# Pool-engine schedule in the fast path: splitting the mean update, and regrouping and pacing the record gathers

A Trainium2 kernel in raw Bass, reviewed for correctness before it was run.

## The reference

~~~python
import numpy as np
import jax
import jax.numpy as jnp
def _softmax(x, axis=-1):
    return jax.nn.softmax(x, axis=axis)
def _gelu(x):
    return jax.nn.gelu(x, approximate=True)
def _silu(x):
    return jax.nn.silu(x)
def _sigmoid(x):
    return jax.nn.sigmoid(x)
def _layernorm(x, axis=-1, eps=1e-05):
    m = jnp.mean(x, axis=axis, keepdims=True)
    v = jnp.var(x, axis=axis, keepdims=True)
    return (x - m) / jnp.sqrt(v + eps)
def _scatter_add(tgt, idx, src, axis=0):
    return tgt.at[idx].add(src)
def _segment_sum(src, seg, n):
    return jax.ops.segment_sum(src, seg, n)
kernel_name = 'mk_adj_preln_d2_adj_r2_2c888b'
def setup_inputs(seed: int=0):
    np.random.seed(seed)
    _w = jnp.asarray
    def _rec_inputs():
        import jax
        import jax.numpy as jnp
        _gk = jax.random.key(seed)
        x = -0.001003 + 1 * jax.random.normal(jax.random.fold_in(_gk, 1), (6144, 128), jnp.float32)
        _a = jax.random.bernoulli(jax.random.fold_in(_gk, 2), 0.000325521, (6144, 6144))
        adj = _a.astype(jnp.int32)
        return (x, adj)
    x, adj = _rec_inputs()
    def _L0_gnn_setup():
        import jax, jax.numpy as jnp
        import numpy as np
        M = 6144
        N = 6144
        D = 128
        TEMPERATURE = 0.07
        NEG_PAD = jnp.float32(-2 ** 32 + 1)
        key = jax.random.key(seed)
        k1, k2, k3, k4 = jax.random.split(key, 4)
        xx_anchor = jax.random.normal(k1, (M, D), dtype=jnp.float32)
        inp = jax.random.normal(k2, (N, D), dtype=jnp.float32)
        adj = (jax.random.uniform(k3, (M, N)) < 0.002).astype(jnp.int32)
        limit = jnp.sqrt(6.0 / (D + D)).astype(jnp.float32)
        weight = jax.random.uniform(k4, (D, D), minval=-limit, maxval=limit, dtype=jnp.float32)
        return {'xx_anchor': xx_anchor, 'input': inp, 'adj': adj, 'weight': weight}
    _L0_gnn_all = _L0_gnn_setup()
    _L0_gnn_in = {k: v for k, v in _L0_gnn_all.items() if k in ('input', 'weight')}
    del _L0_gnn_all
    def _L1_gnn_setup():
        import jax, jax.numpy as jnp
        import numpy as np
        N = 4096
        IN = 128
        OUT = 128
        THR = 0.0001
        ALPHA = 0.2
        NEG = -1000000000.0
        key = jax.random.key(seed)
        k1, k2, k3, k4 = jax.random.split(key, 4)
        inp = jax.random.normal(k1, (N, IN), jnp.float32)
        W = jax.random.normal(k2, (IN, OUT), jnp.float32) * (1.414 * np.sqrt(2.0 / (IN + OUT)))
        a = jax.random.normal(k3, (2 * OUT, 1), jnp.float32) * (1.414 * np.sqrt(2.0 / (2 * OUT + 1)))
        adj = jax.random.randint(k4, (N, N), 0, 2, jnp.int32)
        return {'input': inp, 'W': W, 'a': a, 'adj': adj, 'M': N}
    _L1_gnn_all = _L1_gnn_setup()
    _L1_gnn_in = {k: v for k, v in _L1_gnn_all.items() if k in ('W', 'a')}
    del _L1_gnn_all
    return {'x': x, 'adj': adj, 'L0_gnn_input': _L0_gnn_in['input'], 'L0_gnn_weight': _L0_gnn_in['weight'], 'L1_gnn_W': _L1_gnn_in['W'], 'L1_gnn_a': _L1_gnn_in['a']}
def reference(x, adj, L0_gnn_input, L0_gnn_weight, L1_gnn_W, L1_gnn_a):
    import jax
    import jax.numpy as jnp
    def _L0_gnn_ref(xx_anchor, input, adj, weight):
        import jax, jax.numpy as jnp
        import numpy as np
        M = 6144
        N = 6144
        D = 128
        TEMPERATURE = 0.07
        NEG_PAD = jnp.float32(-2 ** 32 + 1)
        anchor_adj = jnp.einsum('md,de,ne->mn', xx_anchor, weight, input)
        scores = jnp.where(adj > 0, anchor_adj, NEG_PAD)
        atten = jax.nn.softmax(scores / TEMPERATURE, axis=1)
        return atten @ input
    def _L1_gnn_ref(input, W, a, adj, M):
        import jax, jax.numpy as jnp
        import numpy as np
        N = 4096
        IN = 128
        OUT = 128
        THR = 0.0001
        ALPHA = 0.2
        NEG = -1000000000.0
        h = input @ W
        a_src = a[:OUT, 0]
        a_dst = a[OUT:, 0]
        e = jax.nn.leaky_relu((h[:M] @ a_src)[:, None] + (h @ a_dst)[None, :], negative_slope=ALPHA)
        valid = (adj[:M] > 0) & (h.sum(axis=1) != 0)[None, :]
        att = jax.nn.softmax(jnp.where(valid, e, NEG), axis=1)
        att = jnp.where(valid, att, 0.0)
        L = valid.sum(axis=1).astype(h.dtype)
        top = att.max(axis=1)
        attention = jnp.where(att >= THR, att, 0.0) * L[:, None]
        attention = jnp.where((top > THR)[:, None], attention, 0.0)
        h_prime = attention @ h
        return jax.nn.elu(h[:M] + h_prime)
    h = jnp.maximum(_layernorm(x, axis=-1), 0.0)
    x = x + _L0_gnn_ref(h, L0_gnn_input, adj, L0_gnn_weight)
    h = jnp.maximum(_layernorm(x, axis=-1), 0.0)
    x = x + _L1_gnn_ref(h, L1_gnn_W, L1_gnn_a, adj, 6144)
    return x
_drawn_inputs = setup_inputs
def setup_inputs(seed=0):
    import zlib
    import numpy as np
    out = dict(_drawn_inputs(seed))
    spreads = {}
    factors = {}
    for name, (base, spread) in spreads.items():
        noise = np.random.default_rng([zlib.crc32(name.encode()), seed]).standard_normal(out[name].shape)
        drawn = base * np.exp(spread * noise) if base else spread * noise
        out[name] = jnp.asarray(drawn.astype(out[name].dtype))
    for name, factor in factors.items():
        out[name] = (out[name] * factor).astype(out[name].dtype)
    return out
~~~

## The kernel before

This version passed the check below.

Parts that the change does not touch are left out, as marked.

~~~python
import concourse.bass as bass
from concourse import mybir
import itertools
from contextlib import ExitStack
F32 = mybir.dt.float32
BF16 = mybir.dt.bfloat16
I32 = mybir.dt.int32
U32 = mybir.dt.uint32
U8 = mybir.dt.uint8
F8 = mybir.dt.float8e4
ALU = mybir.AluOpType
ACT = mybir.ActivationFunctionType
AX = mybir.AxisListType.X
P = 128
EPS = 1e-5
TEMPERATURE = 0.07
NEG_PAD = float(-2 ** 32 + 1)
NEG = -1000000000.0
THR = 0.0001
ALPHA = 0.2
RSQRT_SEED = float(0x5F3759DF)
LIMIT = 0
# ... lines 23 to 44 left out
def dense_path(nc, x, adj, inp, w0, w1, a, out):
    N, D = x.shape
    T = N // P
    C = 512
    NC = N // C
    Q = C // P
# ... lines 51 to 54 left out
    with ExitStack() as ctx:
        def sb(name, shape, dt=F32):
            return ctx.enter_context(nc.sbuf_tensor("d_" + name, shape, dt))
        def sem(name):
            return ctx.enter_context(nc.semaphore("d_" + name))
        x_all = sb("x_all", [P, T, D])
        key_in = sb("key_in", [P, D])
        values = sb("values", [P, T, D])
# ... lines 63 to 94 left out
        def pb(name):
            return ctx.enter_context(nc.psum_tensor("d_" + name, [P, C], F32))
# ... lines 97 to 103 left out
        with nc.Block() as block:
            @block.sync
            def _(sp):
                sp.dma_start(x_all[:], x_v).then_inc(loaded, 16)
                sp.dma_start(values[:], inp_v).then_inc(loaded, 16)
                sp.dma_start(w_sb[:, 0, :], w0).then_inc(loaded, 16)
# ... lines 110 to 159 left out
        def attention(layer):
# ... lines 161 to 170 left out
            with nc.Block() as block:
# ... lines 172 to 187 left out
                def _(dve):
                    link = Chain(dve, chain)
                    with dve.Fori(0, T) as t:
                        xt = x_all[:, t, :]
                        if layer == 0:
                            layer_norm_relu(link, xt).then_inc(hid_r, 1)
# ... lines 194 to 238 left out
                        else:
                            link(nc.vector.scalar_tensor_tensor(z[:], out_ps[:, 0:D], factor[:], values[:, t, :],
                                                                ALU.mult, ALU.add))
                            nc.vector.tensor_scalar(zneg[:], z[:], 0.0, None, ALU.min).then_inc(z_r, 1)
                            link(nc.vector.tensor_scalar(z[:], z[:], 0.0, -1.0, ALU.max, ALU.add))
                            dve.wait_ge(e_r, t + 1)
# ... lines 245 to 311 left out
        with nc.Block() as block:
            @block.vector
            def _(dve):
                link = Chain(dve, chain)
                with dve.Fori(0, T) as t:
                    layer_norm_relu(link, x_all[:, t, :]).then_inc(hid_r, 1)
                    dve.wait_ge(parts_r, t + 1)
                    link(nc.vector.tensor_scalar(col_valid[:, bass.ds(t * P, P)], out_ps[:, 0:P], 0.0, None,
# ... lines 320 to 330 left out
                    nc.tensor.matmul(tp_ps[1][:, 0:P], hid_t[:], w_sb[:, 1, :], start=True, stop=True)
                    nc.tensor.matmul(tp_ps[1][:, P:2 * P], w_sb[:, 1, :], hid_t[:], start=True,
                                     stop=True).then_inc(both_r, 1)
                    pe.wait_ge(both_kept, 2 * t + 2)
                    pe.wait_ge(valid_kept, t + 1)
                    nc.tensor.matmul(sm_ps[:, 0:P], a_dst_b[:], proj_t[:], start=True, stop=True)
                    nc.tensor.matmul(out_ps[:, 0:P], ones[:], proj_t[:], start=True, stop=True)
                    nc.tensor.matmul(sm_ps[:, 2 * P:2 * P + 1], proj_t[:], a_sb[:, 0:1], start=True,
                                     stop=True).then_inc(parts_r, 1)
            @block.scalar
            def _(act):
                with act.Fori(0, T) as t:
                    act.wait_ge(hid_turned, t + 1)
                    nc.scalar.copy(hid_t[:], tp_ps[0][:, 0:P]).then_inc(hid_kept, 1)
                    act.wait_ge(both_r, t + 1)
                    nc.scalar.copy(values[:, t, :], tp_ps[1][:, 0:P]).then_inc(both_kept, 1)
                    nc.scalar.copy(proj_t[:], tp_ps[1][:, P:2 * P]).then_inc(both_kept, 1)
                    act.wait_ge(parts_r, t + 1)
                    nc.scalar.copy(keys_t[:, bass.ds(t * P, P)], sm_ps[:, 0:P]).then_inc(parts_kept, 1)
                    nc.scalar.copy(src_all[:, bass.ds(t, 1)], sm_ps[:, 2 * P:2 * P + 1]).then_inc(parts_kept, 1)
                    act.wait_ge(parts_kept, 2 * t + 2)
        attention(1)
        stored = sem("stored")
        with nc.Block() as block:
            @block.sync
            def _(sp):
                sp.dma_start(out_v, x_all[:]).then_inc(stored, 16)
                sp.wait_ge(stored, 16)
def fast_path(nc, x, adj, inp, w0, w1, a, out, overflow):
    N, D = x.shape
    T = N // P
    B = 4
    SIZES = [B] * (T // B)
    PART = 16
    NB = len(SIZES)
    FROM = [sum(SIZES[:b]) for b in range(NB)]
    FOLD = 512
    BLOCKS = N // FOLD
    G = 3
    THIRD = N // G
    TB = THIRD // FOLD
    RING = 4
    QUARTERS = 4
    NKEY = QUARTERS * 8
    LEVELS = 3
    SLOTS = 16
    BG = B * G
    LW = 2 * SLOTS + 1
    LP = LW + 1
    FEW = 4
    REC = D + 3
    BIAS_E = 127
    FAR = 1e30
    KEY_BITS = 9
    SMALL = 448
    PIECES = 3
    RW = PIECES * SLOTS
    GAP = 512.0
    Q = 8
    NQ = T // Q
    QG = Q * G
    PK = 3 * PIECES + 1
    inp_v = inp.rearrange("(p t) d -> p t d", p=P)
    a_v = a.rearrange("(k d) o -> d (k o)", k=2)
    tables = [nc.dram_tensor(f"table{g}", [THIRD, REC], F32, kind="Internal").ap() for g in range(G)]
    def rows_of(tensor, b, start=0):
        t0, size = FROM[b] - start, SIZES[b]
        return tensor[t0 * P:(t0 + size) * P, :].rearrange("(p j) d -> p j d", j=size)
    def table_of(b):
        g = FROM[b] * P // THIRD
        return rows_of(tables[g], b, g * THIRD // P)
    def last_of(g):
        return max(b for b in range(NB) if FROM[b] * P < (g + 1) * THIRD)
    ctx = ExitStack()
    with ctx:
        def sb(name, shape, dt=F32):
            return ctx.enter_context(nc.sbuf_tensor(name, shape, dt))
        def sem(name):
            return ctx.enter_context(nc.semaphore(name))
        def bank(name):
            return ctx.enter_context(nc.psum_tensor(name, [P, 512], F32))
        x_all = sb("x_all", [P, T, D])
        E0 = sb("E0", [P, T, REC])
        arena = sb("arena", [P, 2 * T * REC])
        inp_sb = E0[:].rearrange("p t c -> p (t c)")[:, 0:T * D].rearrange("p (t d) -> p t d", d=D)
        ring = arena[:, 0:RING * THIRD].bitcast(I32).rearrange("p (r c) -> p r c", r=RING)
        sign = arena[:, RING * THIRD:RING * THIRD * 3 // 2].bitcast(BF16).rearrange("p (r c) -> p r c", r=RING)
        E = [E0[:]] + [arena[:, i * T * REC:(i + 1) * T * REC].rearrange("p (t c) -> p t c", c=REC) for i in range(2)]
        X_late = arena[:, T * REC:T * REC + BG * D].rearrange("p (e d) -> p e d", d=D)
        R_all = sb("R_all", [P, T * G, P], F8)
        RT_all = sb("RT_all", [P, T * G, P], F8)
        ohs_all = sb("ohs_all", [P, T * G, SLOTS], BF16)
        idx_all = sb("idx_all", [P, T * G], U32)
        idx_near = sb("idx_near", [P, T, G], U32)
        src_all = sb("src_all", [P, T])
        pen_all = sb("pen_all", [P, T, SLOTS], BF16)
        empty_all = sb("empty_all", [P, T])
        keys = sb("keys", [P, 2, B, QUARTERS, 8], I32)
        cand = sb("cand", [P, B, LEVELS, NKEY])
        lists = sb("lists", [P, B, SLOTS])
        lists3 = sb("lists3", [P, 2, B, G, LP], BF16)
# ... lines 432 to 449 left out
        X = sb("X", [P, 2, BG, D])
        mean_w = sb("mean_w", [P, B, D])
        g_r = sb("g_r", [P, B, D])
        g3 = sb("g3", [P, PIECES, B, D], BF16)
# ... lines 454 to 506 left out
        K = [bank("K0"), bank("K1")]
        SA, SB = bank("SA"), bank("SB")
# ... lines 509 to 520 left out
        ws_kept, mean_kept, inp_summed, empty_r, mean_added, RT_r = (sem(s) for s in (
            "ws_kept", "mean_kept", "inp_summed", "empty_r", "mean_added", "RT_r"))
        signed, folded, keys_used = sem("signed"), sem("folded"), sem("keys_used")
        deg_r, pref_r, R_r, lists_r, lists_kept = sem("deg_r"), sem("pref_r"), sem("R_r"), sem("lists_r"), sem("lists_kept")
        idx_r = sem("idx_r")
# ... lines 526 to 532 left out
        table_stored = [sem("table_stored0"), sem("table_stored1")]
        hx_r, hx_turned, hx_kept, g_made, g_high, g3_r = (sem(s) for s in (
            "hx_r", "hx_turned", "hx_kept", "g_made", "g_high", "g3_r"))
        over_r, over_sum = sem("over_r"), sem("over_sum")
        E_r = [[sem(f"E{g}_r{i}") for i in range(NQ)] for g in range(G)]
        h2_r = [sem("h2_r0"), sem("h2_r1")]
        take_r, rows2_r, cen2, ex2_r, pk_r, shares2_r, d2_r, exp2_e_r, RTp2_r, att2_r, z_r, e_r, out_r, out_stored = (
            sem(s) for s in ("take_r", "rows2_r", "cen2", "ex2_r", "pk_r", "shares2_r", "d2_r", "exp2_e_r", "RTp2_r",
                             "att2_r", "z_r", "e_r", "out_r", "out_stored"))
        def tiles(b):
            return bass.ds(FROM[b], SIZES[b])
        def edges(b):
            return bass.ds(FROM[b] * G, SIZES[b] * G)
        def wait(eng, s, value):
            if value > 0:
# ... lines 548 to 578 left out
        RPARTS = [sum((SIZES[k] * G + 3) // 4 for k in range(b)) for b in range(NB + 1)]
# ... lines 580 to 584 left out
        def halves(j):
            return [b for b in range(NB) if FROM[b] // B == j]
        def rows4(j):
            return bass.ds(j * B, B)
# ... lines 589 to 592 left out
        with nc.Block() as block:
            @block.sync
            def _(sp):
# ... lines 596 to 598 left out
                for n in range(NB):
                    for u in range(SIZES[n]):
                        for third in range(G):
                            load = (FROM[n] + u) * G + third
                            wait(sp, signed, load - RING + 1)
                            sp.dma_start(ring[:, load % RING, :],
                                         rows_of(adj, n)[:, u, third * THIRD:(third + 1) * THIRD]
                                         ).then_inc(adj_loaded[load % RING], 16)
                            if load == RING - 1:
# ... lines 608 to 610 left out
                                full = (NB - 2) * B
                                sp.dma_start(x_all[:, 0:full, :].rearrange("p (b j) d -> p b j d", j=B),
                                             x[0:full * P, :].rearrange("(b p j) d -> p b j d", p=P, j=B)
                                             ).then_inc(x_loaded, 16)
                                for b in (NB - 2, NB - 1):
                                    sp.dma_start(x_all[:, tiles(b), :], rows_of(x, b)).then_inc(x_loaded, 16)
                            if load == 2 * RING - 1:
                                sp.dma_start(inp_sb, inp_v).then_inc(inp_loaded, 16)
# ... lines 619 to 624 left out
                def own(j):
                    for b in halves(j):
                        at = FROM[b] - j * B
                        sp.dma_start(hs[:, j % 2, at:at + SIZES[b], :], table_of(b)).then_inc(h2_r[j % 2], 16)
                own(0)
                own(1)
                for j in range(T // B):
# ... lines 632 to 635 left out
                    for b in halves(j):
                        sp.dma_start(rows_of(out, b), x_all[:, tiles(b), :]).then_inc(out_stored, 16)
                sp.wait_ge(out_stored, 16 * NB)
            @block.gpsimd
            def _(pool):
                link = Chain(pool, pool_chain)
                pool.memset(half_c[:], -0.5)
                pool.memset(bits[:], 0.0)
                pool.memset(key_one[:], 0.0)
                link(pool.memset(key_add[:], 0.0))
                for b in range(BLOCKS):
                    last = pool.affine_select(out=bits[:, b, :], in_=bits[:, b, :], compare_op=ALU.not_equal,
                                       fill=float(FOLD // 2 << b), base=0, pattern=[[-1, P]], channel_multiplier=1)
                link(last)
                link(pool.memset(key_one[0:1, :], 1.0))
                link(pool.memset(key_one[32:33, :], 1.0))
                link(pool.memset(key_add[0:1, :], float(FOLD // 2 << BLOCKS)))
                pool.iota(key_add[32:33, :], pattern=[[1, FOLD]], base=-(FOLD // 2), channel_multiplier=0,
                          allow_small_or_imprecise_dtypes=True).then_inc(key_const, 1)
                pool.wait_ge(key_const, 1)
                pool.memset(ident[:], 0.0)
                pool.memset(tri_lt[:], 1.0)
                pool.memset(tri_le[:], 1.0)
                pool.memset(ones[:], 1.0)
                pool.memset(a_sb[:, 2:3], 1.0)
                pool.memset(cum[:, G, :], 0.0)
                pool.memset(hs[:], 0.0)
                pool.memset(step_of[:], 0.0)
                link(pool.memset(zero_c[:], 0.0))
                pool.affine_select(out=ident[:], in_=ident[:], compare_op=ALU.not_equal, fill=1.0, base=0,
                                   pattern=[[-1, P]], channel_multiplier=1)
                link(pool.affine_select(out=step_of[:], in_=step_of[:], compare_op=ALU.not_equal, fill=1.0, base=0,
                                        pattern=[[-1, P]], channel_multiplier=1))
                pool.affine_select(out=step_of[:], in_=step_of[:], compare_op=ALU.not_equal, fill=-1.0, base=1,
                                   pattern=[[-1, P]], channel_multiplier=1)
                pool.affine_select(out=tri_lt[:], in_=tri_lt[:], compare_op=ALU.is_gt, fill=0.0, base=0,
                                   pattern=[[1, P]], channel_multiplier=-1)
                pool.affine_select(out=tri_le[:], in_=tri_le[:], compare_op=ALU.is_ge, fill=0.0, base=0,
                                   pattern=[[1, P]], channel_multiplier=-1)
                pool.iota(iota_b[:], pattern=[[1, P]], base=0, channel_multiplier=0,
                          allow_small_or_imprecise_dtypes=True)
                pool.iota(slot_of[:], pattern=[[0, BG], [-1, SLOTS]], base=0, channel_multiplier=1,
                          allow_small_or_imprecise_dtypes=True).then_inc(pool_const, 1)
                pool.wait_ge(pool_const, 1)
                link.reset()
                def neighbours(b, first, last):
                    pool.wait_ge(idx_r, b + 1)
                    if b < NB - 1:
                        wait(pool, att_r, b - 1)
                    for e in range(first, last):
                        at = FROM[b] * G + e
                        pool.indirect_dma_start(
                            out=x_of(b)[:, e, :], out_offset=None, in_=inp,
                            in_offset=bass.IndirectOffsetOnAxis(ap=idx_all[:, at:at + 1], axis=0)
                        ).then_inc(X_r[b], 16)
                def mean(b):
                    if b == 0:
                        pool.wait_ge(mean_kept, 1)
                    pool.wait_ge(hx_r, b + 1)
                    pool.wait_ge(empty_r, b + 1)
                    size = SIZES[b]
                    link(pool.tensor_tensor(mean_w[:, 0:size], mean_b[:].unsqueeze(1).broadcast_to([P, size, D]),
                                            empty_all[:, tiles(b)].unsqueeze(2).broadcast_to([P, size, D]), ALU.mult))
                    pool.tensor_tensor(x_all[:, tiles(b), :], x_all[:, tiles(b), :], mean_w[:, 0:size], ALU.add
                                       ).then_inc(mean_added, 1)
                    pool.wait_ge(mean_added, b + 1)
                def records(g, i):
                    for t in range(i * Q, (i + 1) * Q):
                        pool.indirect_dma_start(
                            out=E[g][:, t, :], out_offset=None, in_=tables[g],
                            in_offset=bass.IndirectOffsetOnAxis(ap=idx_near[:, t, g:g + 1], axis=0)
                        ).then_inc(E_r[g][i], 16)
                        if t % FEW == FEW - 1:
                            pool.wait_ge(E_r[g][i], 16 * (t - i * Q + 1))
                def third_stored(g):
                    for q in range(2):
                        pool.wait_ge(table_stored[q], 16 * len(range(q, last_of(g) + 1, 2)))
                EARLY = 8
                HALF = BG // 2
                for n in range(1, NB):
                    neighbours(n - 1, 0, HALF)
                    if n >= 2:
                        mean(n - 2)
                    neighbours(n - 1, HALF, BG)
                    if n == EARLY:
                        pool.wait_ge(inp_summed, 1)
                        third_stored(0)
                    if n >= EARLY:
                        records(0, n - EARLY)
                pool.wait_ge(folded, T * G)
                third_stored(1)
                records(1, 0)
                records(1, 1)
                mean(NB - 2)
                neighbours(NB - 1, 0, HALF)
                mean(NB - 1)
                neighbours(NB - 1, HALF, BG)
                for i in range(2, NQ):
                    records(1, i)
                for i in range(NB - EARLY, NQ):
                    records(0, i)
                third_stored(2)
                for i in range(NQ):
                    records(2, i)
            @block.scalar
            def _(act):
                link = Chain(act, act_chain)
                act.wait_ge(key_const, 1)
                def convert(n, c):
                    load = FROM[n] * G + c
                    act.wait_ge(adj_loaded[load % RING], (load // RING + 1) * 16)
                    wait(act, folded, load - RING + 1)
                    nc.scalar.activation(sign[:, load % RING, :], ring[:, load % RING, :], ACT.Sign, bias=half_c[:],
                                         scale=1.0).then_inc(signed, 1)
                def hidden_x(b):
                    act.wait_ge(ln_x_r, (FROM[b] + SIZES[b] - 1) // PART + 1)
                    wait(act, hx_turned, b)
                    for t in range(SIZES[b]):
                        tile = FROM[b] + t
                        last = nc.scalar.activation(hx[:, t, :], x_all[:, tile, :], ACT.Relu,
                                                    bias=shift_x[:, tile:tile + 1], scale=rstd_x[:, tile:tile + 1])
                    last.then_inc(hx_r, 1)
                def keep_turned_x(b):
                    act.wait_ge(hx_turned, b + 1)
                    wait(act, g_made, b)
                    nc.scalar.copy(hx_t[:, 0:SIZES[b]], cols(W0, b)).then_inc(hx_kept, 1)
                def keep_high(b):
                    act.wait_ge(g_made, b + 1)
                    wait(act, spread_r, FROM[b])
                    nc.scalar.copy(g3[:, 0, 0:SIZES[b]], cols(W0, b)).then_inc(g_high, 1)
                def keep_R(b):
                    for i in range(0, SIZES[b] * G, 4):
                        width = min(4, SIZES[b] * G - i)
                        act.wait_ge(R_made, RPARTS[b] + i // 4 + 1)
                        nc.scalar.copy(R_all[:, bass.ds(FROM[b] * G + i, width), :],
                                       one_hot_bank(i // 4)[:, 0:width * P].rearrange("p (e r) -> p e r", r=P),
                                       saturate=False).then_inc(R_r, 1)
                def keep_RT(b):
                    for i in range(0, SIZES[b] * G, 4):
                        width = min(4, SIZES[b] * G - i)
                        act.wait_ge(RT_made, RPARTS[b] + i // 4 + 1)
                        nc.scalar.copy(RT_all[:, bass.ds(FROM[b] * G + i, width), :],
                                       one_hot_bank(parts_of(b) + i // 4)[:, 0:width * P].rearrange("p (e r) -> p e r", r=P),
                                       saturate=False).then_inc(RT_r, 1)
                def keep_h(b):
                    act.wait_ge(h_r, b + 1)
                    wait(act, table_stored[b % 2], 16 * (b // 2))
                    nc.scalar.copy(hs[:, b % 2, 0:SIZES[b], 0:D], cols(W1, b)).then_inc(h_kept, 1)
                def exponent(b):
                    act.wait_ge(centred, b + 1)
                    nc.scalar.activation(ex[:, 0:SIZES[b]], sc[:, 0:SIZES[b]], ACT.Exp, bias=zero_c[:],
                                         scale=1.0 / TEMPERATURE).then_inc(ex_r, 1)
                def exponent_of_edges(b):
                    act.wait_ge(d_r, b + 1)
                    nc.scalar.activation(x_e[:, 0:SIZES[b] * G], d_e[:, 0:SIZES[b] * G], ACT.Exp, bias=zero_c[:],
                                         scale=1.0 / TEMPERATURE).then_inc(exp_e_r, 1)
                def hidden(b):
                    act.wait_ge(ln_r, b + 1)
                    wait(act, hid_turned, b)
                    for t in range(SIZES[b]):
                        last = nc.scalar.activation(hid[:, t, :], x_all[:, FROM[b] + t, :], ACT.Relu,
                                                    bias=shift[:, t:t + 1], scale=rstd[:, t:t + 1])
                    last.then_inc(hid_r, 1)
# ... lines 799 to 848 left out
                def exponent2_of_edges(i):
                    act.wait_ge(d2_r, i + 1)
                    nc.scalar.activation(x2_e, u_e.rearrange("p t g -> p (t g)"), ACT.Exp, bias=zero_c[:],
                                         scale=1.0).then_inc(exp2_e_r, 1)
                for i in range(NQ + 2):
                    if 0 <= i - 1 < NQ:
                        exponent2_of_edges(i - 1)
                    if 0 <= i - 2:
                        elu_parts(2 * (i - 2))
                    if i < NQ:
                        exponent2(i)
                    if 0 <= i - 2:
                        elu_parts(2 * (i - 2) + 1)
            @block.vector
            def _(dve):
# ... lines 864 to 872 left out
                def find(b, u):
                    tile = FROM[b] + u
                    dve.wait_ge(folded, G * (tile + 1))
                    w = FOLD // QUARTERS
                    for q in range(QUARTERS):
                        last = nc.vector.max(keys[:, b % 2, u, q, :], K[tile % 2][:, q * w:(q + 1) * w])
                    last.then_inc(keys_used, 1)
                def decode(b):
                    q, size = b % 2, SIZES[b]
                    w = size * NKEY
                    dve.wait_ge(keys_used, FROM[b] + size)
                    kk = keys[:, q, 0:size].rearrange("p b q e -> p (b q e)")
                    copy(code_f[:, 0:w], kk)
# ... lines 886 to 914 left out
                def spread_lists(b):
                    q, size = b % 2, SIZES[b]
                    ts(pen_all[:, tiles(b), :], above[:, 0, 0:size], -1.0, FAR, ALU.add, ALU.mult)
                    tt(over_list[:, 0:size], over_list[:, 0:size], lists[:, 0:size, SLOTS - 1], ALU.max)
                    ts(empty_all[:, tiles(b)], cum[:, 0, 0:size], 0.0, None, ALU.is_equal).then_inc(empty_r, 1)
                    per_third = lists[:, 0:size].unsqueeze(2).broadcast_to([P, size, G, SLOTS])
                    link(copy(lists3[:, q, 0:size, :, 0:SLOTS], per_third))
# ... lines 922 to 932 left out
                def columns_of_edges(b):
# ... lines 934 to 944 left out
                    for g in range(G):
                        last = ts(idx_near[:, tiles(b), g], idx_f[:, 0:n_e].rearrange("p (b g) -> p b g", g=G)[:, :, g],
                                  float(g * THIRD + 1), float(-g * THIRD - 1), ALU.max, ALU.add)
                    last.then_inc(idx_r, 1)
                def record(b):
                    q, size = b % 2, SIZES[b]
                    dve.wait_ge(h_r, b + 1)
                    part = small_of(b).rearrange("p (b c) -> p b c", c=3)
                    copy(src_all[:, tiles(b)], part[:, :, 0])
                    link(ts(cap[:, 0:size], part[:, :, 2], 0.0, 2 * FAR, ALU.not_equal, ALU.mult))
                    dve.wait_ge(h_kept, b + 1)
                    dst = hs[:, q, 0:size, D + 2]
                    pieces = hs_b[:, q, 0:size]
                    link(stt(dst, cap[:, 0:size], -FAR, part[:, :, 1], ALU.add, ALU.min))
                    link(copy(pieces[:, :, 2 * D], dst))
                    link(tt(dst_w[:, 0:size], dst, pieces[:, :, 2 * D], ALU.subtract))
                    link(copy(pieces[:, :, 2 * D + 1], dst_w[:, 0:size]))
                    tt(pieces[:, :, 2 * D + 2], dst_w[:, 0:size], pieces[:, :, 2 * D + 1], ALU.subtract).then_inc(rec_r, 1)
                def score(b):
                    n_e = SIZES[b] * G
                    dve.wait_ge(X_r[b], n_e * 16)
                    for t in range(SIZES[b]):
                        dve.wait_ge(spread_r, FROM[b] + t + 1)
                        prod = spread_bank(t)[:, 0:G * P].rearrange("p (g d) -> p g d", g=G)
                        link(tt(prod, prod, x_of(b)[:, t * G:(t + 1) * G, :], ALU.mult))
                        last = nc.vector.reduce_sum(s_e[:, b % 2, t * G:(t + 1) * G], prod, AX)
                        last.then_inc(spread_used, 1)
                def pieces_of_scores(b):
                    n_e = SIZES[b] * G
                    s, parts = s_e[:, b % 2, 0:n_e], s3[:, 0:n_e]
                    dve.wait_ge(spread_used, FROM[b] + SIZES[b])
                    link(copy(parts[:, :, 0], s))
                    link(tt(s_w[:, 0:n_e], s, parts[:, :, 0], ALU.subtract))
# ... lines 978 to 987 left out
                def centre(b):
# ... lines 989 to 991 left out
                    link(nc.vector.reduce_sum(score_, SB[:, 0:size * RW].rearrange("p (b c s) -> p b s c", b=size, c=PIECES), AX))
                    link(tt(score_, score_, pen_all[:, tiles(b), :], ALU.add))
                    link(nc.vector.reduce_max(top, score_, AX))
                    tt(score_, score_, mi[:, 0:size, 0:1].broadcast_to([P, size, SLOTS]), ALU.subtract).then_inc(centred, 1)
# ... lines 996 to 1025 left out
                def norms_of_x(k):
                    part = bass.ds(k * PART, PART)
                    for t in range(PART):
                        last = nc.vector.bn_stats(stats[:, t, :], x_all[:, k * PART + t, :])
                    link(last)
                    for t in range(PART):
# ... lines 1032 to 1037 left out
                def add_attention(b):
                    dve.wait_ge(mean_added, b + 1)
                    dve.wait_ge(att_r, b + 1)
                    link(tt(x_all[:, tiles(b), :], x_all[:, tiles(b), :], cols(att_of(b), b), ALU.add))
                    for t in range(SIZES[b]):
                        last = nc.vector.bn_stats(stats[:, t, :], x_all[:, FROM[b] + t, :])
                    link(last)
                    for t in range(SIZES[b]):
# ... lines 1046 to 1115 left out
                def take(i):
                    for g in range(G):
                        dve.wait_ge(E_r[g][i], Q * 16)
                        pieces = E[g][:, rows8(i), D:D + 2].bitcast(BF16)[:, :, 0:PIECES]
                        last = tt(sel[i % 2][:, :, g], ohs_all[:, edges8(i), :].rearrange("p (t g) s -> p t g s", g=G)[:, :, g, :]
# ... lines 1121 to 1147 left out
                def differences2(i):
# ... lines 1149 to 1156 left out
                    link(tt(u_e, u_e, m[:, :, :, 1], ALU.subtract))
                    ts(u_e, u_e, 0.0, None, ALU.min).then_inc(d2_r, 1)
                def weights2(i):
                    dve.wait_ge(exp2_e_r, i + 1)
# ... lines 1161 to 1172 left out
                def result(j):
                    dve.wait_ge(z_r, j + 1)
                    link(stt(x_all[:, rows4(j), :], z[j % 2], 0.0, x_all[:, rows4(j), :], ALU.max, ALU.add))
                    dve.wait_ge(e_r, j + 1)
                    stt(x_all[:, rows4(j), :], zr[j % 2], -1.0, x_all[:, rows4(j), :], ALU.add, ALU.add).then_inc(out_r, 1)
                for i in range(NQ + 2):
                    e1, e2 = 0 <= i - 1 < NQ, 0 <= i - 2
                    if i < NQ:
                        take(i)
                    if e1:
                        differences2(i - 1)
                    if e2:
                        add_own(2 * (i - 2))
                    if i < NQ:
                        centre2(i)
                    if e1:
                        weights2(i - 1)
                        shares2(2 * (i - 1))
                    if e2:
                        add_own(2 * (i - 2) + 1)
                        result(2 * (i - 2))
                    if i < NQ:
                        norm2(i)
                    if e1:
# ... lines 1197 to 1202 left out
            def _(pe):
                mm, tr = nc.tensor.matmul, nc.tensor.transpose
                pe.wait_ge(key_const, 1)
                def fold(n, c):
                    tile, third = FROM[n] + c // G, c % G
                    load = tile * G + third
                    if third == 0:
# ... lines 1210 to 1214 left out
                    for j in range(TB):
                        last = mm(bank_[:], bits[:, third * TB + j, :], sign[:, load % RING, j * FOLD:(j + 1) * FOLD],
                                  start=False, stop=(third == G - 1 and j == TB - 1))
                    last.then_inc(folded, 1)
                def spread(b, t):
                    pe.wait_ge(g3_r, b + 1)
                    pe.wait_ge(R_r, RPARTS[b + 1])
                    pe.wait_ge(RT_r, RPARTS[b + 1])
                    wait(pe, spread_used, FROM[b] + t // 3)
                    for g in range(G):
                        for c in range(PIECES):
                            last = mm(spread_bank(t)[:, g * P:(g + 1) * P], R_all[:, (FROM[b] + t) * G + g, :],
                                      g3[:, c, t, :], start=(c == 0), stop=(c == PIECES - 1))
                    last.then_inc(spread_r, 1)
# ... lines 1229 to 1236 left out
                def make_R(b):
                    pe.wait_ge(below_r, b + 1)
                    wait(pe, spread_used, FROM[b])
                    for i in range(0, SIZES[b] * G, 4):
                        width = min(4, SIZES[b] * G - i)
                        if i // 4 >= 2:
                            pe.wait_ge(R_r, RPARTS[b] + i // 4 - 1)
                        mm(one_hot_bank(i // 4)[:, 0:width * P], step_of[:],
                           below[:, i:i + width].rearrange("p e r -> p (e r)"), start=True, stop=True).then_inc(R_made, 1)
                def make_RT(b):
                    n = parts_of(b)
                    for k in range(n):
                        width = min(4, SIZES[b] * G - 4 * k)
                        if n + k - 2 < n:
                            pe.wait_ge(R_r, RPARTS[b] + n + k - 1)
# ... lines 1252 to 1257 left out
                def edges_lists(b):
                    pe.wait_ge(R_r, RPARTS[b + 1])
                    pe.wait_ge(lists3_r, b + 1)
                    for t in range(SIZES[b]):
                        for g in range(G):
                            e = t * G + g
                            last = mm(SA[:, e * LW:(e + 1) * LW], R_all[:, FROM[b] * G + e, :],
                                      lists3[:, b % 2, t, g, 0:LW], start=True, stop=True)
                    last.then_inc(lists_r, 1)
                def rows(b):
                    pe.wait_ge(so_r, b + 1)
                    pe.wait_ge(RT_r, RPARTS[b + 1])
                    for t in range(SIZES[b]):
                        for g in range(G):
                            e = t * G + g
                            last = mm(SB[:, t * RW:(t + 1) * RW], RT_all[:, FROM[b] * G + e, :],
                                      pick3[:, e].rearrange("p c s -> p (c s)"), start=(g == 0), stop=(g == G - 1))
                    last.then_inc(rows_r, 1)
                def edge_shares(b):
                    pe.wait_ge(p_r, b + 1)
                    for t in range(SIZES[b]):
                        for g in range(G):
                            e = t * G + g
                            at = B * RW + e * 2 * PIECES
                            last = mm(SB[:, at:at + 2 * PIECES], R_all[:, FROM[b] * G + e, :],
                                      mi3[:, t].rearrange("p c k -> p (c k)"), start=True, stop=True)
                    last.then_inc(pe_r, 1)
# ... lines 1285 to 1294 left out
                def turn_hx(b):
                    pe.wait_ge(hx_r, b + 1)
                    wait(pe, g3_r, b)
                    wait(pe, spread_used, FROM[b])
                    for t in range(SIZES[b]):
                        last = tr(W0[:, t * P:(t + 1) * P], hx[:, t, :], ident[:])
# ... lines 1301 to 1312 left out
                def project_hid(b):
                    pe.wait_ge(hid_kept, b + 1)
                    pe.wait_ge(lists_kept, min(b + 3, NB))
                    wait(pe, rec_r, b)
                    for t in range(SIZES[b]):
# ... lines 1318 to 1389 left out
                def attend2(j):
# ... lines 1391 to 1396 left out
                    last.then_inc(att2_r, 1)
                for i in range(NQ + 2):
                    if 0 <= i - 1 < NQ:
                        edge_shares2(i - 1)
                    if 0 <= i - 2:
                        attend2(2 * (i - 2) + 1)
                    if i < NQ:
                        rows2(i)
                    if 0 <= i - 1 < NQ:
                        attend2(2 * (i - 1))
def build(nc, *args):
    with nc.sbuf_tensor("overflow", [P, 1], I32) as overflow:
# ... lines 1409 to 1413 left out
INPUTS = ["x", "adj", "L0_gnn_input", "L0_gnn_weight", "L1_gnn_W", "L1_gnn_a"]
def kernel(**inputs):
# ... lines 1416 to 1420 left out
    for name in INPUTS:
        array = np.ascontiguousarray(inputs[name])
        arrays["in_" + name] = array
        args.append(nc.dram_tensor("in_" + name, array.shape, mybir.dt.from_np(array.dtype), kind="ExternalInput").ap())
    out = nc.dram_tensor("out_x", arrays["in_x"].shape, F32, kind="ExternalOutput").ap()
# ... lines 1426 to 1429 left out
~~~

## The change

The change reorders the GpSimd queue so that gathers of neighbour rows are not held up by the mean update or by bursts of second-layer record gathers. `mean` is split into `scale_mean`, which needs `empty_r` (and `mean_kept` at b = 0), and `add_mean`, which needs `hx_r`; in the loop each goes between groups of four neighbour gathers. Records of the first third are fetched up to twelve tiles per block in groups of four, paced by the fold count. After the last fold, the remaining means and neighbours go first, and the three tables' records follow.

~~~diff
--- before.py
+++ after.py
@@ -377,8 +377,9 @@
     BG = B * G
     LW = 2 * SLOTS + 1
     LP = LW + 1
     FEW = 4
+    SPARE = 0
     REC = D + 3
     BIAS_E = 127
     FAR = 1e30
     KEY_BITS = 9
@@ -687,57 +688,65 @@
                         pool.indirect_dma_start(
                             out=x_of(b)[:, e, :], out_offset=None, in_=inp,
                             in_offset=bass.IndirectOffsetOnAxis(ap=idx_all[:, at:at + 1], axis=0)
                         ).then_inc(X_r[b], 16)
-                def mean(b):
+                def scale_mean(b):
                     if b == 0:
                         pool.wait_ge(mean_kept, 1)
-                    pool.wait_ge(hx_r, b + 1)
                     pool.wait_ge(empty_r, b + 1)
                     size = SIZES[b]
                     link(pool.tensor_tensor(mean_w[:, 0:size], mean_b[:].unsqueeze(1).broadcast_to([P, size, D]),
                                             empty_all[:, tiles(b)].unsqueeze(2).broadcast_to([P, size, D]), ALU.mult))
-                    pool.tensor_tensor(x_all[:, tiles(b), :], x_all[:, tiles(b), :], mean_w[:, 0:size], ALU.add
+                def add_mean(b):
+                    pool.wait_ge(hx_r, b + 1)
+                    pool.tensor_tensor(x_all[:, tiles(b), :], x_all[:, tiles(b), :], mean_w[:, 0:SIZES[b]], ALU.add
                                        ).then_inc(mean_added, 1)
                     pool.wait_ge(mean_added, b + 1)
-                def records(g, i):
-                    for t in range(i * Q, (i + 1) * Q):
+                def records(g, first, last):
+                    for t in range(first, last):
                         pool.indirect_dma_start(
                             out=E[g][:, t, :], out_offset=None, in_=tables[g],
                             in_offset=bass.IndirectOffsetOnAxis(ap=idx_near[:, t, g:g + 1], axis=0)
-                        ).then_inc(E_r[g][i], 16)
+                        ).then_inc(E_r[g][t // Q], 16)
                         if t % FEW == FEW - 1:
-                            pool.wait_ge(E_r[g][i], 16 * (t - i * Q + 1))
+                            pool.wait_ge(E_r[g][t // Q], 16 * (t % Q + 1 - SPARE))
                 def third_stored(g):
                     for q in range(2):
                         pool.wait_ge(table_stored[q], 16 * len(range(q, last_of(g) + 1, 2)))
                 EARLY = 8
-                HALF = BG // 2
                 for n in range(1, NB):
-                    neighbours(n - 1, 0, HALF)
+                    neighbours(n - 1, 0, 4)
                     if n >= 2:
-                        mean(n - 2)
-                    neighbours(n - 1, HALF, BG)
+                        scale_mean(n - 2)
+                    neighbours(n - 1, 4, 8)
+                    if n >= 2:
+                        add_mean(n - 2)
+                    neighbours(n - 1, 8, BG)
                     if n == EARLY:
                         pool.wait_ge(inp_summed, 1)
                         third_stored(0)
                     if n >= EARLY:
-                        records(0, n - EARLY)
+                        for k in range(3):
+                            first = 12 * (n - EARLY) + 4 * k
+                            if first + 4 <= FROM[n]:
+                                pool.wait_ge(folded, min((FROM[n] + SIZES[n]) * G + 2 * k + 2, T * G))
+                                records(0, first, first + 4)
                 pool.wait_ge(folded, T * G)
+                scale_mean(NB - 2)
+                add_mean(NB - 2)
+                neighbours(NB - 1, 0, 4)
+                scale_mean(NB - 1)
+                neighbours(NB - 1, 4, 8)
+                add_mean(NB - 1)
+                neighbours(NB - 1, 8, BG)
                 third_stored(1)
-                records(1, 0)
-                records(1, 1)
-                mean(NB - 2)
-                neighbours(NB - 1, 0, HALF)
-                mean(NB - 1)
-                neighbours(NB - 1, HALF, BG)
-                for i in range(2, NQ):
-                    records(1, i)
-                for i in range(NB - EARLY, NQ):
-                    records(0, i)
+                records(1, 0, 3 * Q)
+                records(0, FROM[NB - 1], T)
                 third_stored(2)
-                for i in range(NQ):
-                    records(2, i)
+                records(2, 0, 3 * Q)
+                for i in range(3, NQ):
+                    for g in (1, 2):
+                        records(g, i * Q, (i + 1) * Q)
             @block.scalar
             def _(act):
                 link = Chain(act, act_chain)
                 act.wait_ge(key_const, 1)
~~~

## The check

The check is the build for the chip, then a run in the instruction-level simulator with its race detector on. The run must end, and the outputs must be finite and agree with the reference within bounds. The ways it can end:

A. it passes
B. a data race: two accesses to the same memory (SBUF, PSUM or DRAM) that nothing orders, a PSUM bank conflict among them
C. a semaphore race: a wait that different increments can meet, or an increment or clear that is not ordered with a wait and can change what the wait sees
D. deadlock or hang: instructions wait on each other for ever, whether the build finds the cycle, the simulator stops, or the run times out
E. NaN or inf turns up in an output or on the way
F. wrong values: finite, but they differ from the reference by more than the check allows
G. a read of memory that was never written or still holds another tile's data, or an access out of bounds
H. the build refuses the kernel: no space, an operand or instruction that the hardware rules do not allow, or a check of the builder such as low-precision accumulation
I. the chip stops the program with an error

## The review, before the run

Constants: T=48, NB=12, G=3, Q=8, FEW=4, THIRD=2048, REC=131, EARLY=8.

**Pacing waits (least trust).** Inside the loop, `pool.wait_ge(folded, min((FROM[n] + SIZES[n]) * G + 2 * k + 2, T * G))` asks for 110/112/114 at n=8, 122/124/126 at n=9, 134/136/138 at n=10 and 144 at n=11.
- For n=8 to 10 this reaches up to six folds into block n+1. While Pool waits, it withholds `neighbours(n)` and `add_mean(n-1)`.
- A cycle needs one of the first six folds of block n+1 to depend on `score(n)` or `add_attention(n-1)`.
- Those folds cover tiles 4(n+1) and 4(n+1)+1. The alternating `K[tile % 2]` banks tie them to finds of block n.
- `make_R(n)` waits `spread_used` at FROM[n], so it needs `score(n-1)`. The gathers of n-1 are issued before the wait.
- `project_hid(n-2)` needs `add_mean(n-2)`, which is also issued before the wait.
- In the old order, `mean(n-1)` already sat behind `idx_r` of block n. Its consumer therefore already had to come after `columns_of_edges(n)`.
- At n=11 the wait is the old post-loop `folded` wait moved ahead of the last early records, with no neighbour or mean work displaced.
- The main PE, ACT and DVE interleaving is left out, so a small deadlock risk remains.

**Coverage of `records(0, …)`.** The starts are 0,4,8 / 12,16,20 / 24,28,32 / 36,40. Start 44 is refused by `first + 4 <= FROM[n]` (48 > 44). The tail call `records(0, FROM[NB - 1], T)` does 44..47. Every tile is fetched once.

**`idx_near` ready.** `neighbours(n - 1, …)` has waited `idx_r` ≥ n, so tiles below 4n = FROM[n] are written. The guard stays inside that. The tail follows `neighbours(11)`, which waits `idx_r` ≥ 12. Safe.

**`E_r` counts.** Each octet gets 8 × 16 = 128, which is what `take` waits for. Inner waits are 64 and 128 with SPARE=0. Each equals all increments issued so far on that semaphore, so no later DMA can satisfy it early. This fits the Trainium skill's DMA page, where only the full count means the data has landed. Octet 5 of third 0 is split: 40..43 waits 64, and 44..47 waits 128. Correct.

**Tables.** `third_stored(0)` still precedes the first third-0 gather, `third_stored(1)` precedes `records(1, 0, 3 * Q)`, and `third_stored(2)` precedes all third-2 gathers. The last loop gives 24..47 for both g=1 and g=2, so coverage is complete.

**Aliases.**
- E[0] covers `inp_sb`; `inp_summed` is waited at n=8.
- E[1] is arena 0..6287 over the adjacency ring, written after `folded` reaches 144.
- `X_late` is arena 6288..7823, over ring slot 3 and E[2]. `neighbours(11)` follows the 144 wait.
- E[2] is written only after block 11's table is stored, hence after its attention has read `X_late`. E[1] ends where `X_late` begins.

**Mean split.**
- `mean_w` is a single buffer. `scale_mean(b)` goes through `link`, which completes it before `add_mean(b)` reads.
- `add_mean(b)` waits `mean_added` before `scale_mean(b+1)` overwrites.
- That wait orders the overwrite after the read, without relying on Pool's program order.
- `scale_mean` does not touch `x_all`, so moving `hx_r` into `add_mean` still protects the ReLU's read.
- `mean_kept` is still waited at b=0.

**Tail order.** `add_mean(11)` waits `hx_r` = 12, which leads back to `score(9)`, not `score(11)`. The old code also did this mean before finishing `neighbours(11)`. No cycle.

**X double buffer.** `neighbours` keeps its `att_r` wait in all three slices. 4+4+4 = 12 gathers match `n_e * 16`.

**Numerics and build.** The arithmetic is the same. Every visible call of `records` and `mean` is updated, and no visible use of `HALF` remains.

Chances: A 83%, B 4%, C 2%, D 7%, E 1%, F 1%, G 1%, H 1%, I 0%.

Forecast: A

## The result

The version passed the check.

## An earlier try

An earlier version of this change failed with a semaphore race:

~~~text
SemaphoreRace: Pool (I-884) waits for semaphore $178 E0_r0 >= 48, which can be met by Pool (I-873) (incremented it to 16), Pool (I-876) (incremented it to 32), Pool (I-879) (incremented it to 48) and also by Pool (I-876) (incremented it to 32), Pool (I-879) (incremented it to 48), Pool (I-882) (incremented it to 64): on hardware the wait may pass after either.
~~~

From that version to this one:

~~~diff
--- before.py
+++ after.py
@@ -372,19 +372,19 @@
     RING = 4
     QUARTERS = 4
     NKEY = QUARTERS * 8
     LEVELS = 3
     SLOTS = 16
     BG = B * G
     LW = 2 * SLOTS + 1
     LP = LW + 1
     FEW = 4
-    SPARE = 1
+    SPARE = 0
     REC = D + 3
     BIAS_E = 127
     FAR = 1e30
     KEY_BITS = 9
     SMALL = 448
     PIECES = 3
     RW = PIECES * SLOTS
     GAP = 512.0
     Q = 8
~~~

## Why

**The record-gather wait, which an earlier try decides.** `records` issues gathers that increment `E_r[g][t // Q]`. After every fourth one it runs `pool.wait_ge(E_r[g][t // Q], 16 * (t % Q + 1 - SPARE))`.

The earlier try differed only in `SPARE = 1`. Its first failing wait is on E0_r0 at 48, and 48 = 16 × (3 + 1 − 1), so t = 3. That is trip n = 8, k = 0, where `first` is 0. By then the gathers for t = 0..3 are in flight, worth 64. The tool lists two triples of increments that reach 48: I-873, I-876, I-879, or I-876, I-879, I-882. Nothing orders the four, so passing the wait does not say which three have landed.

With `SPARE = 0` the thresholds are 64 at t % 8 = 3 and 128 at t % 8 = 7. Each equals every increment issued so far on that semaphore, so only one set can meet it. Octet 5 of table 0 is split between trip 11 (40..43) and `records(0, FROM[NB - 1], T)` (44..47). Because the count uses `t % Q`, it still gives 64 and then 128.

The wait guards no data by itself. The reader in `take` has its own `dve.wait_ge(E_r[g][i], Q * 16)`, which is the full 128.

**The new `folded` waits.** In Pool's code order, trip n = 8 issues `neighbours(7)` and `add_mean(6)`, and then waits for `folded` at 110, 112 and 114. `neighbours(8)` and `add_mean(7)` come after, in trip 9. Blocks 0 to 8 give 108 folds, so the wait needs up to six folds of block 9. It would hang if PE placed one of those folds, or ACT or DVE placed a step that such a fold waits for, behind work that needs the gathers of block 8 or the mean of block 7. The visible waits do not require that: `make_R(8)` needs `spread_used` at 32, which is `score(7)`, whose gathers are already issued. The order of calls on PE, ACT and DVE in this phase is left out, so the completed run is what closes this. At n = 11, `min(..., T * G)` caps the target at 144. Without the cap it would ask for 146 at k = 0 and 148 at k = 1 (the guard skips k = 2) where only 144 increments exist, and Pool would wait for ever at the first (not run).

**Indices and coverage.** `if first + 4 <= FROM[n]` keeps gathers inside blocks whose `idx_r` wait has passed. At n = 11 it refuses `first` = 44, and the tail call fetches those four tiles. Without the guard, `idx_near` of block 11 could be read before it is written, and tiles 44..47 would be gathered twice (not run).

**Mean halves.** `scale_mean` writes the single `mean_w` through `link`. `add_mean` waits `hx_r` before it changes `x_all`, and ends with `pool.wait_ge(mean_added, b + 1)`, so the next `scale_mean` cannot overwrite `mean_w` during the read. The moved `hx_r` wait stays in front of Pool's only write to `x_all`.

**Shared arena.** E[1] is columns 0..6287 and E[2] is 6288..12575. `ring` and `sign` fill 0..12287, and `X_late` is 6288..7823. `pool.wait_ge(folded, T * G)` precedes every write to these on Pool. `third_stored(2)` precedes `records(2, 0, 3 * Q)`. Block 11's table can be stored only after its attention, and so after `X_late` has been read.

**Not settled.** How far ahead the fold target could go before it deadlocks, and whether the new order is faster, are not shown.

## On a chip

The Trainium skill's page on debugging hangs lists too many descriptors for the Pool queue's SBUF carveout as a cause of hangs. The code issues twelve neighbour gathers per block without Pool waiting for those gathers to complete, and then record gathers in fours, so how many may be outstanding on a chip is left open. No chip run or timing is shown.

## The review in hindsight

The forecast was right. The step that decided it is the `E_r` count: "Each equals all increments issued so far on that semaphore, so no later DMA can satisfy it early." That is exactly the property the earlier try lacked with `SPARE = 1`, where four gathers were out and the wait asked for three.

The `folded` waits were worked out with numbers. The remaining doubt was put on the hidden interleaving, which was fair, since only the run could close it.

One step is firmer than the printed code allows. "The alternating `K[tile % 2]` banks tie them to finds of block n" relies on a wait inside `fold` whose lines are left out. Only the finds' side, `dve.wait_ge(folded, G * (tile + 1))`, is visible. The conclusion did not depend on it alone.

## What to carry to other kernels

When a throttle wait sits behind several DMAs on one semaphore, compare its threshold with everything issued so far on that semaphore. If it asks for fewer, different subsets may meet it, and the race detector can refuse it, as it did here, even though the real reader waits for the full count. When a loop is regrouped so that one semaphore's gathers are split over two calls, recount the threshold at each wait. When a queue gets a new wait on another engine's progress, list what that queue has not yet issued and check that the awaited step does not need any of it.
